# A change to a kernel

A Trainium2 kernel in raw Bass. Each change is traced through the code before it is run; then its result is given, and at the end why.

## The inputs

From the reference program:

~~~python
kernel_name = 'mk_adaln_d1_jaxref_r2_1c199f'
~~~

The reference program's inputs, by name, type and shape:

~~~text
L0_attn_x: float32 [1, 8192, 512]
L0_attn_Wq: float32 [1024, 512]
L0_attn_Wk: float32 [1024, 512]
L0_attn_Wv: float32 [1024, 512]
L0_attn_Wo: float32 [512, 1024]
L0_attn_Wg: float32 [1024, 512]
L0_attn_Wog: float32 [1024, 512]
L0_attn_Wd: float32 [16, 512]
L0_attn_bd: float32 [16]
L0_attn_norm_w: float32 [1024]
L0_ffn_W_r: float32 [512, 512]
L0_ffn_W_k: float32 [512, 512]
L0_ffn_W_v: float32 [512, 512]
L0_ffn_mu_r: float32 [512]
L0_ffn_mu_k: float32 [512]
L0_c: float32 [1, 512]
L0_wmod: float32 [512, 3072]
~~~

## The kernel

This version passes the check below. Parts that the changes do not touch are left out, as marked.

~~~python
from contextlib import ExitStack
import concourse.bass as bass
from concourse import mybir
F32 = mybir.dt.float32
F32R = mybir.dt.float32r
ALU = mybir.AluOpType
ACT = mybir.ActivationFunctionType
P = 128
DM = 512
HID = 1024
H = 16
DH = HID // H
TOK = 8192
CH = 128
NC = 2
T = NC * CH
NT = TOK // T
KD = DM // P
NP = HID // P
LN_EPS = 1e-5
RMS_EPS = 1.1920928955078125e-07
SA, CA, GA, SB, CB, GB = range(6)
def hold(eng, sem, value):
    if isinstance(value, int) and value <= 0:
        return
    eng.wait_ge(sem, value)
def signals(nc, ctx, prefix, names):
    return {n: ctx.enter_context(nc.semaphore(f"{prefix}_{n}")) for n in names.split()}
# ... lines 29 to 32 left out
def norm_parts(nc, ctx, name, sets):
    n = {"s": signals(nc, ctx, name, "x stats mv var_eps rstd xn")}
    for part, shape in (("x", [P, NC, DM]), ("stats", [P, sets, NC, 6]), ("mv", [P, sets, NC, 2]),
                        ("var_eps", [P, sets, NC]), ("rstd", [P, sets, NC])):
        n[part] = ctx.enter_context(nc.sbuf_tensor(f"{name}_norm_{part}", shape, F32))
    return n
def prepare(nc, t, jobs, name, norm=None, x_first=None, first=None):
    NS, NB = 4, 4
    is_mod = [len(job) == 2 for job in jobs]
    scales = [not m and job[1] is not None for m, job in zip(is_mod, jobs)]
    before = lambda flags, n: sum(flags[:n])
    banks_before = lambda n: 4 * (n - before(is_mod, n))
# ... lines 45 to 55 stand in the diff
            NV = 2 * KD + NP
            wd_rows = ctx.enter_context(nc.sbuf_tensor("wd_rows", [H, DM], F32))
            vec_rows = ctx.enter_context(nc.sbuf_tensor("vec_rows", [NV, P], F32))
            c_col = ctx.enter_context(nc.sbuf_tensor("c_col", [P, KD], F32))
            silu = ctx.enter_context(nc.sbuf_tensor("silu", [P, 3, KD], F32))
            wd_ps = ctx.enter_context(nc.psum_tensor("wd_ps", [P, 512], F32))
        block = ctx.enter_context(nc.Block())
        @block.sync
        def _(sp):
            for n, job in enumerate(jobs):
                if n >= NS:
                    m = n - NS
                    if scales[m]:
                        sp.wait_ge(s["scaled"], before(scales, m + 1))
                    else:
                        sp.wait_ge(s["read"], m + 1)
                sp.dma_start(stage[n % NS][:, :, :], job[0]).then_inc(loaded[n % NS], 16)
                if n == 1 and norm:
                    sp.dma_start(norm["x"][:, :, :], x_first).then_inc(norm["s"]["x"], 16)
                if n == 0 and first:
                    sp.dma_start(c_col[:, :], first["c"].rearrange("a (p t) -> (a p) t", t=KD)).then_inc(s["small"], 16)
                    sp.dma_start(wd_rows[:, :], first["wd"]).then_inc(s["small"], 16)
                    for vec, r0, rows in (("mu_r", 0, KD), ("mu_k", KD, KD), ("norm_w", 2 * KD, NP)):
                        sp.dma_start(vec_rows[r0:r0 + rows, :],
# ... lines 80 to 82 left out
        def _(pe):
            if first:
                pe.wait_ge(s["masks"], 1)
            for n, job in enumerate(jobs):
                if is_mod[n]:
                    m = before(is_mod, n)
                    pe.wait_ge(s["sum"], KD * (m + 1))
                    hold(pe, s["mod_out"], m - 1)
                    for b in range(KD):
                        last = nc.tensor.matmul(mod_ps[m % 2][:, b:b + 1], sums[:, m % 2, b * P:(b + 1) * P],
                                                t["ones"][:, 0:1], start=True, stop=True)
                    last.then_inc(s["read"], 1)
                    continue
                if scales[n]:
                    pe.wait_ge(s["scaled"], before(scales, n + 1))
                else:
                    pe.wait_ge(loaded[n % NS], 16 * (n // NS + 1))
                src = scaled if scales[n] else stage[n % NS]
                for k in range(4):
                    m = banks_before(n) + k
                    hold(pe, s["lo"], m - NB + 1)
# ... lines 104 to 106 left out
                    if k < 3:
                        last.then_inc(s["turned"], 1)
                last.then_inc(s["read"], 1)
# ... lines 110 to 116 left out
        def bank_ready(eng, n, k):
            if k < 3:
                eng.wait_ge(s["turned"], 3 * (n - before(is_mod, n)) + k + 1)
            else:
                eng.wait_ge(s["read"], n + 1)
        @block.gpsimd
        def _(pool):
            if first:
                pool.wait_ge(s["filled"], 1)
                one = t["ones"][:, :]
                nc.gpsimd.affine_select(out=t["ident"][:, :], in_=one, compare_op=ALU.is_equal, fill=0.0, base=0,
                                        pattern=[[-1, P]], channel_multiplier=1)
                nc.gpsimd.affine_select(out=t["upto"][:, :], in_=one, compare_op=ALU.is_ge, fill=0.0, base=0,
                                        pattern=[[1, P]], channel_multiplier=-1)
                nc.gpsimd.affine_select(out=t["after"][:, :], in_=one, compare_op=ALU.is_gt, fill=0.0, base=0,
                                        pattern=[[-1, P]], channel_multiplier=1).then_inc(s["masks"], 1)
            if norm:
                pool.wait_ge(norm["s"]["var_eps"], 1)
                nc.gpsimd.tensor_tensor(norm["rstd"][:, 0, :], norm["var_eps"][:, 0, :], t["minus_half"][:, 0:NC],
# ... lines 136 to 143 stand in the diff
                        pool.wait_ge(s["read"], earlier[-1] + 1)
                    for r in range(4):
                        last = nc.gpsimd.tensor_scalar(scaled[:, r, :], stage[n % NS][:, r, :], job[1][:, r:r + 1],
                                                       1.0, ALU.mult, ALU.mult)
                    last.then_inc(s["scaled"], 1)
        @block.scalar
        def _(act):
# ... lines 151 to 154 left out
            for n, job in enumerate(jobs):
                if is_mod[n]:
                    continue
                for k, (hi, _, col_scale) in enumerate(job[2]):
                    m = banks_before(n) + k
                    bank_ready(act, n, k)
                    if col_scale is None:
                        nc.scalar.copy(hi, bank[m % NB][:, :]).then_inc(s["hi"], 1)
                    else:
                        nc.scalar.activation(hi, bank[m % NB][:, :], ACT.Copy, scale=col_scale).then_inc(s["hi"], 1)
        @block.vector
        def _(dve):
            if first:
                nc.vector.memset(t["half"][:, :], 0.5)
                nc.vector.memset(t["ones"][:, :], 1.0).then_inc(s["filled"], 1)
                nc.vector.memset(t["minus_half"][:, :], -0.5)
                nc.vector.memset(t["zeros"][:, :], 0.0)
                dve.wait_ge(s["exp"], 1)
                nc.vector.tensor_scalar(silu[:, 1, :], silu[:, 0, :], 1.0, None, ALU.add).then_inc(s["one"], 1)
                dve.wait_ge(s["one"], 1)
                nc.vector.reciprocal(silu[:, 2, :], silu[:, 1, :]).then_inc(s["one"], 1)
                dve.wait_ge(s["one"], 2)
# ... lines 177 to 200 stand in the diff
                    dve.wait_ge(norm["s"]["x"], 16)
                    for c in range(NC):
                        last = nc.vector.bn_stats(norm["stats"][:, 0, c, :], norm["x"][:, c, :])
                    last.then_inc(norm["s"]["stats"], 1)
                    dve.wait_ge(norm["s"]["stats"], 1)
                    for c in range(NC):
                        last = nc.vector.bn_aggr(norm["mv"][:, 0, c, :], norm["stats"][:, 0, c, :])
                    last.then_inc(norm["s"]["mv"], 1)
                    dve.wait_ge(norm["s"]["mv"], 1)
                    nc.vector.tensor_scalar(norm["var_eps"][:, 0, :], norm["mv"][:, 0, :, 1], LN_EPS, None,
                                            ALU.add).then_inc(norm["s"]["var_eps"], 1)
                if n == 4 and norm:
                    dve.wait_ge(norm["s"]["rstd"], 1)
                    for c in range(NC):
                        nc.vector.tensor_scalar(norm["x"][:, c, :], norm["x"][:, c, :], norm["mv"][:, 0, c, 0:1],
                                                norm["rstd"][:, 0, c:c + 1], ALU.subtract,
                                                ALU.mult).then_inc(norm["s"]["xn"], 1)
                if is_mod[n]:
                    m = before(is_mod, n)
                    dve.wait_ge(loaded[n % NS], 16 * (n // NS + 1))
                    for k in range(KD):
                        rows, weight = stage[n % NS][:, k, :], t["silu_c"][:, k:k + 1]
                        if k == 0:
                            if first:
                                dve.wait_ge(s["silu"], 1)
                            nc.vector.tensor_scalar(sums[:, m % 2, :], rows, weight, None, ALU.mult).then_inc(s["sum"], 1)
                        else:
                            dve.wait_ge(s["sum"], KD * m + k)
                            nc.vector.scalar_tensor_tensor(out=sums[:, m % 2, :], in0=rows, scalar=weight, in1=sums[:, m % 2, :],
                                                           op0=ALU.mult, op1=ALU.add).then_inc(s["sum"], 1)
                    if unfinished is not None:
                        finish_mod(unfinished)
                    unfinished = n
                    continue
                if unfinished is not None:
                    finish_mod(unfinished)
                    unfinished = None
                for k, (hi, lo, col_scale) in enumerate(job[2]):
                    m = banks_before(n) + k
                    dve.wait_ge(s["hi"], m + 1)
                    if col_scale is None:
                        nc.vector.tensor_tensor(lo, bank[m % NB][:, :], hi.bitcast(F32),
                                                ALU.subtract).then_inc(s["lo"], 1)
                    else:
                        nc.vector.scalar_tensor_tensor(out=lo, in0=bank[m % NB][:, :], scalar=col_scale,
                                                       in1=hi.bitcast(F32), op0=ALU.mult,
                                                       op1=ALU.subtract).then_inc(s["lo"], 1)
                if n == 1 and first:
# ... lines 249 to 254 left out
                    nc.vector.tensor_copy(t["mu"][:, :, :],
                                          vecs[:, 0:2 * KD].rearrange("p (m k) -> p m k", m=2)).then_inc(s["mu"], 1)
                    nc.vector.tensor_copy(t["norm_w"][:, :], vecs[:, 2 * KD:])
                    dve.wait_ge(s["mu"], 1)
                    nc.vector.tensor_scalar(t["one_minus_mu"][:, :, :], t["mu"][:, :, :], -1.0, 1.0, ALU.mult, ALU.add)
KINDS = "gqk"
VZ = (512 + H) // 2
USES = [(kind, b) for b in range(4) for kind in KINDS] + [("v", b) for b in range(4)]
# ... lines 263 to 269 stand in the diff
        def ps(name, shape):
            return ctx.enter_context(nc.psum_tensor(name, shape, F32))
        x = norm["x"]
        hT = sb("hT", [P, KD, T])
        h_hi = sb("h_hi", [P, KD, T], F32R)
        h_lo = sb("h_lo", [P, KD, T], F32R)
        q = sb("q", [P, NP, T])
        kg = sb("kg", [P, NP, T])
        v = sb("v", [P, NC, HID])
        o = sb("o", [P, 2, NC, CH])
        prob = sb("prob", [P, 2, 4, CH])
# ... lines 281 to 283 left out
        state = sb("state", [P, NP, DH])
        held = sb("held", [P, 2, DH])
        mid = sb("mid", [P, 2, DH])
        kw = sb("kw", [P, NC, P])
        qg = sb("qg", [P, 2, T])
        grown = sb("grown", [P, 2, T])
        gate = sb("gate", [P, 2, T])
        stats, mv, var_eps, rstd = (norm[part][:, 0] for part in ("stats", "mv", "var_eps", "rstd"))
        zt = sb("zt", [P, 3, NC, H])
        cum_out = sb("cum_out", [2 * NC * H, CH])
        w_new = sb("w_new", [P, 4, NC * H])
# ... lines 295 to 300 stand in the diff
        psO, psN = psP[:, :, 0, :], psP[0:2 * NC * H, 0, 1, :]
# ... lines 302 to 309 stand in the diff
        grow = [ctx.enter_context(nc.semaphore(f"a_grow{n}")) for n in range(2)]
        block = ctx.enter_context(nc.Block())
        def evacuated(eng, i, u):
            if u < 0:
                i, u = i - 1, u + NU
                if isinstance(i, int) and i < 0:
                    return
            kind, b = USES[u]
            if kind == "k":
                hold(eng, s["k"], NP * i + b + 1)
            else:
                hold(eng, s["by_act"], NA * i + BY_ACT.index(USES[u]) + 1)
# ... lines 322 to 324 left out
            return NA * i + BY_ACT.index(use) + 1
        def spread_rows(sp, i, p):
            hold(sp, s["e"], NP * i + p - 3)
            sp.dma_start(cum_rows[:, p % 4, :, :].rearrange("p (h c) t -> p h (c t)", h=2),
                         cum_b[i, 0, 2 * p:2 * p + 2, :].unsqueeze(0).to_broadcast([P, 2, T])
                         ).then_inc(spread[p % 4], 16)
        def grow_rows(sp, i, p):
            hold(sp, s["qg"], NP * i + p - 1)
# ... lines 333 to 338 stand in the diff
        def sp_tile(sp, i, gla, proj, prep, opens=False):
            j = i - 1
            for p in range(NP):
# ... lines 342 to 347 stand in the diff
                    grow_rows(sp, j, p + 2)
                if p == 7 and proj:
                    sp.wait_ge(s["n_rows"], 16 * (i + 1))
                    for pair in range(4):
                        spread_rows(sp, i, pair)
                    for pair in range(2):
                        grow_rows(sp, i, pair)
                if gla and (p > 0 or not opens):
                    store_o(sp, j if p else j - 1, (p - 1) % NP)
                if p == 6 and proj:
                    sp.wait_ge(s["n_out"], i + 1)
                    sp.dma_start(cum_v[i], cum_out[:, :]).then_inc(s["n_rows"], 16)
                if p == 0 and proj:
                    sp.wait_ge(s["h_lo"], KD * (i + 1))
                    for part, h in enumerate((h_hi, h_lo)):
                        sp.dma_start(h_v[i, :, part, :, :], h[:, :, :].bitcast(F32)).then_inc(s["h_kept"], 16)
        @block.sync
# ... lines 365 to 370 stand in the diff
                sp_tile(sp, i, True, True, 2)
            sp_tile(sp, NT - 2, True, True, 1)
            sp_tile(sp, NT - 1, True, True, 0)
            sp_tile(sp, NT, True, False, 0)
            store_o(sp, NT - 1, NP - 1)
            for n in range(2):
                sp.wait_ge(store[n], 16 * NP // 2 * NT)
            sp.wait_ge(s["h_kept"], 32 * NT)
        def project(i, kind, b, pe, turns_decay=False):
# ... lines 380 to 382 left out
            for k in range(KD):
                if u == 0:
                    pe.wait_ge(s["h_lo"], KD * i + k + 1)
                if kind == "v":
                    c, at, n = (b // 2, b % 2 * VZ, VZ) if b < 4 else (b - 4, 0, 512)
                    hh, hl = (a[:, k, c * CH:(c + 1) * CH] for a in (h_hi, h_lo))
                    wh, wl = (a[:, k, at:at + n] for a in W["v0" if b < 4 else "v1"])
                    last = three_passes(nc, bank[:, 0:n], hh, hl, wh, wl, k == 0, k == KD - 1)
                else:
                    wh, wl = (a[:, k, b * P:(b + 1) * P] for a in W[kind])
# ... lines 393 to 396 left out
            last.then_inc(s["proj"], 1)
# ... lines 398 to 406 left out
        def weigh_v(pe, n, p):
            pe.wait_ge(s["prob"], n + 1)
            pe.wait_ge(s["mid"], n + 1)
            pe.wait_ge(s["held"], n + 1)
            pe.wait_ge(s["qg"], n + 1)
            hold(pe, s["o"], n)
            for c in range(NC):
                for h in range(2):
                    side = (h + c) % 2
                    nc.tensor.matmul(psO[side * DH:(side + 1) * DH, h, :], v[:, c, p * P + h * DH:p * P + (h + 1) * DH],
                                     prob[:, p % 2, 2 * h + c, :], start=True, stop=False, tile_position=(0, side * DH))
        def add_held(pe, p):
            for c, s_in in enumerate((held, mid)):
                for h in range(2):
                    r, side = slice(h * DH, (h + 1) * DH), (h + c) % 2
                    last = nc.tensor.matmul(psO[side * DH:(side + 1) * DH, h, :], s_in[r, p % 2, :],
# ... lines 423 to 432 stand in the diff
                    pe.wait_ge(s["k"], n + 1)
                    hold(pe, s["prob"], n)
                    for c in range(NC):
                        last = nc.tensor.transpose(psX[:, c, :], kg[:, p, c * CH:(c + 1) * CH], t["ident"][:, :])
                    last.then_inc(s["kT"], 1)
                if p == 6 and proj:
                    pe.wait_ge(s["g_raw"], i + 1)
                    pe.wait_ge(s["hT"], KD * (i + 2 if prep else i + 1))
                    for n3, m in enumerate(("upto", "after", "ones")):
# ... lines 442 to 444 left out
                if p == 0 and gla:
                    project(j, "v", 4, pe)
                if p > 0 and proj:
                    project(i, "g", p - 1, pe)
                if gla:
                    if p > 0 or not opens:
                        if p == 7 and proj:
                            pe.wait_ge(s["n_out"], i + 1)
                        weigh_v(pe, n - 1, (p - 1) % NP)
                    pe.wait_ge(s["kw"], n + 1)
                    hold(pe, s["state"], n)
                    pe.wait_ge(s["by_act"], act_done(j, ("q", p)))
                    pe.wait_ge(s["by_act"], act_done(j, ("v", 5 if p > 3 else 3)))
                    for c in range(NC):
                        for h in range(2):
                            r = slice(h * DH, (h + 1) * DH)
                            last = nc.tensor.matmul(psK[r, c, :], kw[:, c, r],
                                                    v[:, c, p * P + h * DH:p * P + (h + 1) * DH],
                                                    start=True, stop=True, tile_position=(0, h * DH))
                    last.then_inc(s["inc"], 1)
                    for c in range(NC):
                        for b in range(2):
                            for h in range(2):
                                r, rows = slice(h * DH, (h + 1) * DH), slice(b * DH, (b + 1) * DH)
                                last = nc.tensor.matmul(psS[rows, h, c, :], kg[r, p, c * CH + b * DH:c * CH + (b + 1) * DH],
                                                        q[r, p, c * CH:(c + 1) * CH], start=True, stop=True,
                                                        tile_position=(h * DH, b * DH))
                    last.then_inc(s["score"], 1)
                    if p > 0 or not opens:
                        add_held(pe, (p - 1) % NP)
                if p == 0 and gla:
                    project(j, "v", 5, pe)
                if p > 0 and proj:
                    project(i, "q", p - 1, pe)
                    if p == 6:
                        pe.wait_ge(s["w_new"], i + 1)
                        if gla:
                            hold(pe, s["o"], n)
                    project(i, "k", p - 1, pe, p == 6)
                if p == 4 and proj:
                    for b in range(4):
                        project(i, "v", b, pe)
            if proj:
# ... lines 488 to 501 left out
        def affine_h(act, n):
            hold(act, s["h_lo"], KD * n)
            for k in range(KD):
                act.wait_ge(s["xT"], KD * n + 2 * (k // 2) + 2)
                nc.scalar.activation(hT[:, k, :], psT[:, k, :], ACT.Identity, bias=t["mod"][:, SA, k:k + 1],
                                     scale=t["ca1"][:, k:k + 1]).then_inc(s["hT"], 1)
        def round_h(act, i):
            act.wait_ge(s["hT"], KD * (i + 1))
            hold(act, s["proj"], NU * i)
# ... lines 511 to 513 left out
        def copy_v(act, i, b):
            bank = psJ[USES.index(("v", b)) % 2]
            act.wait_ge(s["proj"], proj_done(i, ("v", b)))
            hold(act, s["gla"], NP * (i - 1) + (4 if b < 4 else 8))
# ... lines 518 to 524 left out
            last.then_inc(s["by_act"], 1)
        def copy_g(act, i, b):
            act.wait_ge(s["proj"], proj_done(i, ("g", b)))
            hold(act, s["k"], NP * i + b - 1)
            nc.scalar.activation(gate[:, b % 2, :], psJ[USES.index(("g", b)) % 2][:, 0:T], ACT.Tanh,
                                 scale=0.5).then_inc(s["by_act"], 1)
# ... lines 531 to 535 left out
        def copy_q(act, i, b):
            act.wait_ge(s["proj"], proj_done(i, ("q", b)))
            hold(act, s["score"], NP * (i - 1) + b + 1)
            hold(act, s["qg"], NP * (i - 1) + b + 1)
            nc.scalar.copy(q[:, b, :], psJ[USES.index(("q", b)) % 2][:, 0:T]).then_inc(s["by_act"], 1)
        def turn_decay(act, i):
            act.wait_ge(s["cum"], i + 1)
            hold(act, s["cur"], i)
# ... lines 544 to 546 left out
        def keep_state(act, j, p):
            n = NP * j + p
            hold(act, s["state"], n + 1 - NP)
            hold(act, s["gla"], n - 1)
            nc.scalar.copy(held[:, p % 2, :], state[:, p, :]).then_inc(s["held"], 1)
        def copy_o(act, n, p, j):
            act.wait_ge(s["gla"], n + 1)
            hold(act, store[p % 2], 16 * (NP // 2 * j + p // 2))
            nc.scalar.copy(o[:, p % 2, :, :], psO[:, :, :]).then_inc(s["o"], 1)
        def act_tile(act, i, gla, proj, prep, opens=False):
            j = i - 1
            for p in range(NP):
                n = NP * j + p
                if gla:
                    act.wait_ge(s["mask"], n + 1)
                    hold(act, s["gla"], n - 1)
                    if p == 0:
                        act.wait_ge(s["cur"], i)
                    for c in range(NC):
                        for h in range(2):
                            last = nc.scalar.activation(prob[:, p % 2, 2 * h + c, :], cum_rows[:, p % 4, 2 * h + c, :], ACT.Exp,
# ... lines 568 to 570 left out
                    if p == 6 and proj:
# ... lines 572 to 574 left out
                if p > 0 and proj:
# ... lines 576 to 578 left out
                if gla and (p > 0 or not opens):
                    copy_o(act, n - 1, (p - 1) % NP, j if p else j - 1)
                if p == 0 and gla:
                    copy_v(act, j, 4)
                if p == 0 and proj:
                    round_h(act, i)
                if p > 0 and proj:
                    copy_q(act, i, p - 1)
                if p == 4 and proj:
                    for b in range(4):
                        copy_v(act, i, b)
                if p == 6 and proj and not gla:
                    turn_decay(act, i)
                if p == (2 if gla else 5) and prep:
                    affine_h(act, i + 1)
            if proj:
# ... lines 595 to 597 left out
        def _(act):
            affine_h(act, 0)
            act.wait_ge(s["zero"], 1)
# ... lines 601 to 608 left out
        def norm_stats(dve, n):
# ... lines 610 to 619 left out
            nc.vector.tensor_scalar(var_eps[:, :], mv[:, :, 1], LN_EPS, None, ALU.add).then_inc(s["var_eps"], 1)
        def norm_x(dve, n):
            dve.wait_ge(s["rstd"], n + 1)
            for c in range(NC):
                nc.vector.tensor_scalar(x[:, c, :], x[:, c, :], mv[:, c, 0:1], rstd[:, c:c + 1], ALU.subtract,
                                        ALU.mult).then_inc(s["xn"], 1)
# ... lines 626 to 629 left out
        def gate_k(dve, i, b):
            dve.wait_ge(s["by_act"], act_done(i, ("g", b)))
            dve.wait_ge(s["proj"], proj_done(i, ("k", b)))
            hold(dve, s["score"], NP * (i - 1) + b + 1)
            nc.vector.scalar_tensor_tensor(out=kg[:, b, :], in0=gate[:, b % 2, :], scalar=1.0,
                                           in1=psJ[USES.index(("k", b)) % 2][:, 0:T], op0=ALU.add,
                                           op1=ALU.mult).then_inc(s["k"], 1)
        def grow_q(dve, j, p):
            n = NP * j + p
            dve.wait_ge(s["by_act"], act_done(j, ("q", p)))
            dve.wait_ge(grow[p % 2], 16 * (NP // 2 * j + p // 2 + 1))
# ... lines 641 to 650 stand in the diff
                                            t["bd"][:, :].unsqueeze(1).to_broadcast([P, NC, H]),
                                            ALU.add).then_inc(s["zb"], 1)
                    dve.wait_ge(s["zb"], i + 1)
                    nc.vector.scalar_tensor_tensor(out=zt[:, 2, :, :], in0=zt[:, 1, :, :], scalar=-1.0,
                                                   in1=zt[:, 1, :, :], op0=ALU.mult, op1=ALU.min).then_inc(s["softin"], 1)
                if gla:
                    if p == 0:
                        dve.wait_ge(s["cur"], i)
                    dve.wait_ge(s["kT"], n + 1)
                    hold(dve, s["inc"], n)
                    nc.vector.tensor_tensor(
                        kw[:, :, :].rearrange("p c (h d) -> p c h d", h=2),
                        psX.rearrange("p c (h d) -> p c h d", h=2),
                        w_cur[:, 2, :, 2 * p:2 * p + 2].unsqueeze(3).to_broadcast([P, NC, 2, DH]),
                        ALU.mult).then_inc(s["kw"], 1)
                    grow_q(dve, j, p)
                    dve.wait_ge(s["score"], n + 1)
                    dve.wait_ge(s["held"], n + 1)
                    nc.vector.scalar_tensor_tensor(out=mid[:, p % 2, :], in0=state[:, p, :], scalar=w_all[:, 0, p:p + 1],
                                                   in1=psK[:, 0, :], op0=ALU.mult, op1=ALU.add).then_inc(s["mid"], 1)
                    dve.wait_ge(s["mid"], n + 1)
                    nc.vector.scalar_tensor_tensor(out=state[:, p, :], in0=mid[:, p % 2, :], scalar=w_all[:, 1, p:p + 1],
                                                   in1=psK[:, 1, :], op0=ALU.mult, op1=ALU.add).then_inc(s["state"], 1)
                    dve.wait_ge(s["e"], n + 1)
                    nc.vector.tensor_tensor(prob[:, p % 2, :, :].rearrange("p (h c) t -> p h c t", h=2),
                                            prob[:, p % 2, :, :].rearrange("p (h c) t -> p h c t", h=2), psS, ALU.mult).then_inc(s["prob"], 1)
                if p == 0 and proj:
                    for k in range(KD):
                        rest_h(dve, i, k)
                if p == 5 and proj:
                    dve.wait_ge(s["l"], i + 1)
                    nc.vector.scalar_tensor_tensor(out=zt[:, 0, :, :], in0=zt[:, 1, :, :], scalar=0.0, in1=zt[:, 2, :, :],
                                                   op0=ALU.max, op1=ALU.add).then_inc(s["soft"], 1)
                    dve.wait_ge(s["soft"], i + 1)
                    nc.vector.tensor_scalar(g_raw[:, :].rearrange("p (h c) -> p c h", c=NC), zt[:, 0, :, :], -1.0, None,
                                            ALU.mult).then_inc(s["g_raw"], 1)
                if p == 6 and proj:
# ... lines 688 to 690 left out
                if p == 0 and not gla:
# ... lines 692 to 697 left out
                if p > 0 and proj:
                    gate_k(dve, i, p - 1)
            if proj:
                dve.wait_ge(s["w_new"], i + 1)
                hold(dve, s["state"], NP * i)
# ... lines 703 to 706 left out
                nc.vector.tensor_copy(w_cur[:, :, :, :], w_new[:, 0:3, :].rearrange("p a (h c) -> p a c h", c=NC)).then_inc(s["cur"], 1)
                gate_k(dve, i, NP - 1)
        @block.vector
        def _(dve):
            nc.vector.memset(state[:, :, :], 0.0).then_inc(s["zero"], 1)
            dve.wait_ge(s["zero"], 1)
# ... lines 713 to 722 left out
        def mask_rows(pool, i, p, fill):
            pool.wait_ge(spread[p % 4], 16 * (NP // 4 * i + p // 4 + 1))
            hold(pool, s["mask"], NP * i + p)
            nc.gpsimd.tensor_tensor(tick[:, 1:2], t["zeros"][:, :], t["zeros"][:, :], ALU.mult)
            nc.gpsimd.affine_select(out=cum_rows[:, p % 4, :, :], in_=cum_rows[:, p % 4, :, :], compare_op=ALU.is_ge,
                                    fill=fill, base=0, pattern=[[0, 4], [1, CH]],
                                    channel_multiplier=-1).then_inc(s["mask"], 1)
        def pool_tile(pool, i, gla, proj, prep, fill):
            j = i - 1
            for p in range(NP):
                if gla:
                    mask_rows(pool, j, p, fill)
                if p == 0 and not gla:
# ... lines 736 to 748 left out
def output_pass(nc, t, W, x_v, o_v, h_v, out_v):
    with ExitStack() as ctx:
        def sb(name, shape, dt=F32):
            return ctx.enter_context(nc.sbuf_tensor(name, shape, dt))
        def ps(name, shape):
            return ctx.enter_context(nc.psum_tensor(name, shape, F32))
# ... lines 755 to 759 left out
        og = sb("og", [P, 2, 2, T])
# ... lines 761 to 787 left out
        s = signals(nc, ctx, "b", "xb ol hl og sg sq sum4 sum2 sum1 ss ve3 rstd3 z zh zl wo x1 "
                 "st2 mv2 ve2 rstd2 xn2 xT2 h2 prev mixr xr_hi xr prevk mixk xk_hi xk last rr rs kt relu k2 ka_hi ka "
                 "kv fin1 fin keep store zero")
        block = ctx.enter_context(nc.Block())
        def load_h(sp, i):
            for part, h in enumerate((h_hi, h_lo)):
                sp.dma_start(h[:, :, :].bitcast(F32), h_v[i, :, part, :, :]).then_inc(s["hl"], 16)
        def load_o(sp, i):
            for h in range(2):
                for side in range(2):
                    c = (h + side) % 2
                    sp.dma_start(o[h * DH:(h + 1) * DH, :, c * CH:(c + 1) * CH],
                                 o_v[i, side * DH:(side + 1) * DH, :, h, :]).then_inc(s["ol"], 16)
        def sp_tile(sp, i, att, ffn, prep):
            j = i - 1
            if att:
                hold(sp, s["keep"], i)
                sp.dma_start(x1[:, :, :], x_v[i]).then_inc(s["xb"], 16)
            if prep:
                sp.wait_ge(s["og"], 4 * (i + 1))
# ... lines 808 to 845 left out
        def pe_tile(pe, i, att, ffn, prep, behind=False):
# ... lines 847 to 849 left out
            if att:
                pe.wait_ge(s["hl"], 32 * (i + 1))
                for n in range(4):
# ... lines 853 to 856 left out
                    for b in range(2 * n, 2 * n + 2):
                        for k in range(KD):
                            wh, wl = (a[:, k, b * P:(b + 1) * P] for a in W["og"])
                            last = three_passes(nc, psG[n % 2][:, b % 2 * T:(b % 2 + 1) * T], wh, wl, h_hi[:, k, :],
                                                h_lo[:, k, :], k == 0, k == KD - 1)
                    last.then_inc(s["og"], 1)
            if ffn and behind:
                turn_x2(pe, j)
            if att:
                pe.wait_ge(s["sum1"], i + 1)
                hold(pe, s["fin1"], NC * j)
                for c in range(NC):
                    last = nc.tensor.matmul(psR[0][:, c:c + 1], sq[:, 0, c * CH:(c + 1) * CH], t["ones"][:, 0:1],
# ... lines 870 to 872 left out
                for c in range(NC):
                    ready = [(2 * n, pe, s["zl"], 4 * i + n + 1) for n in range(4)]
                    rows_product(psW[c], z_hi, z_lo, W["o"], c, 0, NP, ready if c == 0 else ()).then_inc(s["wo"], 1)
            if ffn:
# ... lines 877 to 880 left out
                for c in range(NC):
                    rows_product(psR[c], ra_hi, ra_lo, W["r"], c, 0, KD).then_inc(s["rr"], 1)
            if ffn:
# ... lines 884 to 886 left out
                for n in range(KD):
                    for k in range(KD):
                        wh, wl = (a[:, k, n * P:(n + 1) * P] for a in W["k2"])
# ... lines 890 to 893 left out
                for c in range(NC):
                    ready = [(k, pe, s["ka"], KD * j + k + 1) for k in range(KD)]
                    rows_product(psR[c], ra_hi, ra_lo, W["v2"], c, 0, KD, ready if c == 0 else ()).then_inc(s["kv"], 1)
# ... lines 897 to 904 left out
        def act_tile(act, i, att, ffn, prep):
# ... lines 906 to 909 left out
            if att:
# ... lines 911 to 915 left out
                for n in range(4):
                    act.wait_ge(s["og"], 4 * i + n + 1)
                    hold(act, s["z"], 4 * i + n - 1)
                    nc.scalar.activation(og[:, n % 2, :, :], psG[n % 2][:, :].rearrange("p (b t) -> p b t", b=2),
# ... lines 920 to 925 left out
            if ffn:
                hold(act, s["last"], j + 1)
                for k in range(KD):
                    act.wait_ge(s["xT2"], KD * j + 2 * (k // 2) + 2)
                    nc.scalar.activation(h2[:, k, 1:T + 1], psT[:, k, :], ACT.Identity, bias=t["mod"][:, SB, k:k + 1],
                                         scale=t["cb1"][:, k:k + 1]).then_inc(s["h2"], 1)
# ... lines 932 to 936 left out
            if ffn:
                for n in range(KD):
# ... lines 939 to 942 left out
                    nc.scalar.activation(relu[:, n % 2, 1, :], relu[:, n % 2, 0, :], ACT.Square).then_inc(s["k2"], 1)
        @block.scalar
        def _(act):
            act.wait_ge(s["zero"], 1)
# ... lines 947 to 952 left out
        def row_stats(dve, n):
# ... lines 954 to 962 left out
            nc.vector.tensor_scalar(var_eps[:, 0, :], mv[:, :, 1], LN_EPS, None, ALU.add).then_inc(s["ve2"], 1)
        def norm_second(dve, n):
            dve.wait_ge(s["rstd2"], n + 1)
            hold(dve, s["xT2"], KD * n)
            for c in range(NC):
                nc.vector.tensor_scalar(x2n[:, c, :], x1[:, c, :], mv[:, c, 0:1], rstd[:, 0, c:c + 1],
                                        ALU.subtract, ALU.mult).then_inc(s["xn2"], 1)
        def shift_mix(dve, j, m, hi, lo, s_prev, s_mix, s_hi, s_lo):
            for k in range(KD):
                last = nc.vector.tensor_scalar(prev[:, k, :], h2[:, k, 0:T], t["one_minus_mu"][:, m, k:k + 1], None,
                                               ALU.mult)
            last.then_inc(s_prev, 1)
            dve.wait_ge(s_prev, j + 1)
            for k in range(KD):
                last = nc.vector.scalar_tensor_tensor(out=mix[:, k, :], in0=h2[:, k, 1:T + 1],
                                                      scalar=t["mu"][:, m, k:k + 1], in1=prev[:, k, :],
                                                      op0=ALU.mult, op1=ALU.add)
            last.then_inc(s_mix, 1)
            dve.wait_ge(s_mix, j + 1)
            nc.vector.tensor_copy(hi[:, :, :], mix[:, :, :]).then_inc(s_hi, 1)
            dve.wait_ge(s_hi, j + 1)
            nc.vector.tensor_tensor(lo[:, :, :], mix[:, :, :], hi[:, :, :].bitcast(F32), ALU.subtract).then_inc(s_lo, 1)
# ... lines 985 to 988 left out
        def dve_tile(dve, i, att, ffn, prep):
            j = i - 1
            if att:
                dve.wait_ge(s["sq"], 2 * (i + 1))
                for n in range(4):
                    cols = o[:, 2 * n:2 * n + 2, :]
                    dve.wait_ge(s["sg"], 4 * i + n + 1)
                    nc.vector.tensor_tensor(cols, cols, og[:, n % 2, :, :], ALU.mult).then_inc(s["z"], 1)
# ... lines 997 to 1000 left out
                nc.vector.tensor_scalar(var_eps[:, 1, :], psR[0][:, 0:NC], 1.0 / HID, RMS_EPS, ALU.mult,
                                        ALU.add).then_inc(s["ve3"], 1)
# ... lines 1003 to 1010 left out
                nc.vector.tensor_copy(h2[:, :, 0:1], h2[:, :, T:T + 1]).then_inc(s["last"], 1)
            if att:
                dve.wait_ge(s["rstd3"], i + 1)
                dve.wait_ge(s["xb"], 16 * (i + 1))
                for c in range(NC):
                    dve.wait_ge(s["wo"], NC * i + c + 1)
                    nc.vector.scalar_tensor_tensor(out=x1[:, c, :], in0=psW[c][:, :], scalar=rstd[:, 1, c:c + 1],
                                                   in1=x1[:, c, :], op0=ALU.mult, op1=ALU.add).then_inc(s["x1"], 1)
                dve.wait_ge(s["x1"], NC * (i + 1))
                row_stats(dve, i)
            if ffn:
                dve.wait_ge(s["rr"], NC * (j + 1))
                for n in range(KD):
                    dve.wait_ge(s["k2"], KD * j + n + 1)
# ... lines 1025 to 1030 left out
            if ffn:
                for c in range(NC):
                    dve.wait_ge(s["kv"], NC * j + c + 1)
                    nc.vector.tensor_tensor(r[:, c, :], psR[c][:, :], r[:, c, :], ALU.mult).then_inc(s["fin1"], 1)
                    dve.wait_ge(s["fin1"], NC * j + c + 1)
                    nc.vector.tensor_tensor(r[:, c, :], x1_old[:, c, :], r[:, c, :], ALU.add).then_inc(s["fin"], 1)
# ... lines 1037 to 1040 left out
        def _(dve):
            nc.vector.memset(h2[:, :, 0:1], 0.0).then_inc(s["zero"], 1)
            dve.wait_ge(s["zero"], 1)
# ... lines 1044 to 1054 left out
        def pool_tile(pool, i, att, ffn, prep):
            if att:
                pool.wait_ge(s["sq"], 2 * (i + 1))
                nc.gpsimd.tensor_tensor(sq[:, 0:4, :], sq[:, 0:4, :], sq[:, 4:8, :], ALU.add).then_inc(s["sum4"], 1)
                pool.wait_ge(s["sum4"], i + 1)
                nc.gpsimd.tensor_tensor(sq[:, 0:2, :], sq[:, 0:2, :], sq[:, 2:4, :], ALU.add).then_inc(s["sum2"], 1)
                pool.wait_ge(s["sum2"], i + 1)
                nc.gpsimd.tensor_tensor(sq[:, 0, :], sq[:, 0, :], sq[:, 1, :], ALU.add).then_inc(s["sum1"], 1)
# ... lines 1063 to 1071 left out
def adaln_gla_block(nc, x, wq, wk, wv, wo, wg, wog, wd, bd, norm_w, w_r, w_k, w_v, mu_r, mu_k, c, wmod, out):
    o_dram = nc.dram_tensor("o_dram", (NT, P, NP, T), F32).ap()
    x_v = x.rearrange("a (i c p) d -> (a i) p c d", c=NC, p=CH)
    out_v = out.rearrange("a (i c p) d -> (a i) p c d", c=NC, p=CH)
    cum_dram = nc.dram_tensor("cum_dram", (NT, 2 * NC * H, CH), F32).ap()
    cum_v = cum_dram
    cum_b = cum_dram.rearrange("i (a h c) t -> i a h (c t)", a=2, c=NC)
    h_dram = nc.dram_tensor("h_dram", (NT, P, 2, KD * T), F32).ap()
    h_v = h_dram.rearrange("i p a (k t) -> i p a k t", k=KD)
    o_v = o_dram.rearrange("i p b (c t) -> i p b c t", c=NC)
    with ExitStack() as ctx:
        t = {}
        for name, shape, dt in (
            ("ones", [P, P], F32), ("ident", [P, P], F32), ("upto", [P, P], F32), ("after", [P, P], F32),
            ("zeros", [P, 1], F32), ("minus_half", [P, 4], F32), ("bd", [P, H], F32),
            ("mu", [P, 2, KD], F32), ("one_minus_mu", [P, 2, KD], F32), ("norm_w", [P, NP], F32),
            ("silu_c", [P, KD], F32), ("mod", [P, 6, KD], F32), ("ca1", [P, KD], F32), ("cb1", [P, KD], F32),
            ("ga", [P, KD], F32), ("gb", [P, KD], F32),
            ("half", [P, 1], F32),
        ):
            t[name] = ctx.enter_context(nc.sbuf_tensor(f"c_{name}", shape, dt))
        small = {"c": c, "wd": wd, "bd": bd, "mu_r": mu_r, "mu_k": mu_k, "norm_w": norm_w}
        wmod_v = wmod.rearrange("(p t) (v n) -> v p t n", t=KD, v=6)
        def pair(ctx2, name, blocks, width):
            return [ctx2.enter_context(nc.sbuf_tensor(f"w_{name}_{part}", [P, blocks, width], F32R))
                    for part in ("hi", "lo")]
        def rows(w, n):
            return w.rearrange("(n r p) d -> n p r d", r=4, p=P)[n]
        with ExitStack() as first:
            W = {name: pair(first, name, KD, HID) for name in "qgk"}
            W["v0"] = pair(first, "v0", KD, 512 + H)
            norm = norm_parts(nc, first, "an", 1)
            first.enter_context(nc.sbuf_tensor("a_filler", [P, 8], F32))
            W["v1"] = pair(first, "v1", KD, 512)
            t["wd_hi"], t["wd_lo"] = (a[:, :, 512:512 + H] for a in W["v0"])
            jobs = []
            for name, w in (("q", wq), ("g", wg), ("k", wk), ("v", wv)):
                for n in range(2):
                    half = t["half"][:, 0:1] if name == "k" else None
                    into, at = (W[f"v{n}"], 0) if name == "v" else (W[name], n * 512)
                    cols = [(*(a[:, k, at:at + 512] for a in into), half) for k in range(KD)]
                    jobs.append((rows(w, n), None, cols))
# ... lines 1114 to 1120 stand in the diff
                W[name] = pair(second, name, KD, DM)
            cols = {name: [(*(a[:, k, :] for a in W[name]), None) for k in range(KD)] for name in ("r", "k2", "v2")}
            og, o = [], []
            for n in range(2):
                og.append((rows(wog, n), None, [(*(a[:, k, n * 512:(n + 1) * 512] for a in W["og"]), None)
                                                for k in range(KD)]))
# ... lines 1127 to 1135 stand in the diff
        "L0_attn_bd", "L0_attn_norm_w", "L0_ffn_W_r", "L0_ffn_W_k", "L0_ffn_W_v", "L0_ffn_mu_r", "L0_ffn_mu_k", "L0_c",
        "L0_wmod"]
def kernel(**inputs):
    import numpy as _np
    import concourse.bacc as _bacc
    from concourse import mybir as _mybir
    from concourse.bass_utils import run_bass_kernel_spmd as _run
# ... lines 1143 to 1152 left out
~~~

## The check

Each version is built for the chip and then run in the instruction-level simulator with its race detector on. The run must end, and the outputs must be finite and agree with the reference within bounds. A version can fail by a data race, a semaphore race, a deadlock, NaN or inf, wrong values, a read of memory that it has not written, or a refusal by the build. The simulator fills memory that was never written with NaN and refuses most reads of bytes that still belong to an earlier tile.

## Change 1, to the kernel above

~~~diff
--- before.py
+++ after.py
@@ -45,11 +45,10 @@
     with ExitStack() as ctx:
         stage = [ctx.enter_context(nc.sbuf_tensor(f"{name}_stage{n}", [P, 4, 512], F32)) for n in range(NS)]
         scaled = ctx.enter_context(nc.sbuf_tensor(f"{name}_scaled", [P, 4, 512], F32))
-        sign = ctx.enter_context(nc.sbuf_tensor(f"{name}_sign", [P, 4, KD], F32))
         sums = ctx.enter_context(nc.sbuf_tensor(f"{name}_sums", [P, 2, 512], F32))
         bank = [ctx.enter_context(nc.psum_tensor(f"{name}_ps{n}", [P, 512], F32)) for n in range(NB)]
         mod_ps = [ctx.enter_context(nc.psum_tensor(f"{name}_mod{n}", [P, 512], F32)) for n in range(2)]
-        s = signals(nc, ctx, name, "turned hi lo scaled read sum mod_out gate step "
+        s = signals(nc, ctx, name, "turned hi lo scaled read sum mod_out "
                     "small filled masks exp one silu wd wd_hi mu")
         loaded = [ctx.enter_context(nc.semaphore(f"{name}_loaded{n}")) for n in range(NS)]
         if first:
@@ -136,8 +135,6 @@
                                         ALU.pow).then_inc(norm["s"]["rstd"], 1)
             for n, job in enumerate(jobs):
                 if scales[n]:
-                    if before(scales, n) == 0:
-                        pool.wait_ge(s["gate"], sum(1 for m, q in zip(is_mod, jobs) if m and q[1] in (GA, GB)))
                     pool.wait_ge(loaded[n % NS], 16 * (n // NS + 1))
                     earlier = [m for m in range(n) if scales[m]]
                     if earlier:
@@ -177,24 +174,11 @@
                 nc.vector.tensor_tensor(t["silu_c"][:, :], c_col[:, :], silu[:, 2, :], ALU.mult).then_inc(s["silu"], 1)
             def finish_mod(n):
                 v, m = jobs[n][1], before(is_mod, n)
-                gates = sum(1 for mod, job in zip(is_mod[:n], jobs) if mod and job[1] in (GA, GB))
                 dve.wait_ge(s["read"], n + 1)
                 nc.vector.tensor_copy(t["mod"][:, v, :], mod_ps[m % 2][:, 0:KD]).then_inc(s["mod_out"], 1)
                 dve.wait_ge(s["mod_out"], m + 1)
-                g = t["mod"][:, v, :]
-                if v in (CA, CB):
-                    nc.vector.tensor_scalar(t["ca1" if v == CA else "cb1"][:, :], g, 1.0, None, ALU.add)
-                if v in (GA, GB):
-                    nc.vector.tensor_scalar(sign[:, 0, :], g, 0.0, 2.0, ALU.is_ge, ALU.mult)
-                    nc.vector.scalar_tensor_tensor(out=sign[:, 1, :], in0=g, scalar=-1.0, in1=g, op0=ALU.mult,
-                                                   op1=ALU.max).then_inc(s["step"], 1)
-                    dve.wait_ge(s["step"], 2 * gates + 1)
-                    nc.vector.tensor_scalar(sign[:, 2, :], sign[:, 1, :], 0.25, None, ALU.max)
-                    nc.vector.tensor_scalar(sign[:, 3, :], sign[:, 0, :], -1.0, None, ALU.add).then_inc(s["step"], 1)
-                    dve.wait_ge(s["step"], 2 * gates + 2)
-                    nc.vector.tensor_tensor(t["ga" if v == GA else "gb"][:, :], sign[:, 2, :], sign[:, 3, :],
-                                            ALU.mult).then_inc(s["gate"], 1)
-                    dve.wait_ge(s["gate"], gates + 1)
+                if v == CA:
+                    nc.vector.tensor_scalar(t["ca1"][:, :], t["mod"][:, v, :], 1.0, None, ALU.add)
             unfinished = None
             for n, job in enumerate(jobs):
                 if n == 2 and norm:
@@ -263,7 +247,8 @@
 USES += [(kind, b) for b in range(4, NP) for kind in KINDS] + [("v", 4), ("v", 5)]
 BY_ACT = [u for u in USES if u[0] != "k"]
 NU, NA = len(USES), len(BY_ACT)
-def attention_pass(nc, t, W, norm, x_v, o_v, h_v, cum_v, cum_b):
+MODS = (GA, GB, SB, CB)
+def attention_pass(nc, t, W, norm, wmod_v, x_v, o_v, h_v, cum_v, cum_b):
     with ExitStack() as ctx:
         def sb(name, shape, dt=F32):
             return ctx.enter_context(nc.sbuf_tensor(name, shape, dt))
@@ -295,6 +280,9 @@
         w_cur = sb("w_cur", [P, 3, NC, H])
         w_all = sb("w_all", [P, NC, NP])
         tick = sb("tick", [P, 2])
+        m_rows = sb("m_rows", [P, KD, 512])
+        m_sums = sb("m_sums", [P, 512])
+        sign = sb("sign", [P, 4, KD])
         psB = ps("psB", [P, 2, 4, CH])
         psS, psX, psK = psB[:, :, 0:2, :], psB[:, 0, 2:4, :], psB[:, 1, 2:4, 0:DH]
         psP = ps("psP", [P, 2, 4, CH])
@@ -302,8 +290,9 @@
         psJ = [ps(f"psJ{n}", [P, 512]) for n in range(2)]
         psT = ps("psT", [P, KD, T])
         psC = psT[:, 1, NC * H:4 * NC * H]
+        psM = psP[:, 1, 2, 0:KD]
         s = signals(nc, ctx, "a", "xT hT h_hi h_lo h_kept zb softin e1 l soft g_raw cum w_new n_turned n_out n_rows "
-                 "cur proj by_act k e mask score prob kT kw inc mid state held qg gla o zero")
+                 "m_rows m_sum m_read m_out gate cur proj by_act k e mask score prob kT kw inc mid state held qg gla o zero")
         s.update(norm["s"])
         store = [ctx.enter_context(nc.semaphore(f"a_store{n}")) for n in range(2)]
         spread = [ctx.enter_context(nc.semaphore(f"a_spread{n}")) for n in range(4)]
@@ -333,6 +322,9 @@
             sp.dma_start(grown[:, p % 2, :],
                          cum_b[i, 1, 2 * p:2 * p + 2, :].unsqueeze(1).to_broadcast([2, DH, T])
                          ).then_inc(grow[p % 2], 16)
+        def load_mod(sp, m):
+            hold(sp, s["m_sum"], KD * m)
+            sp.dma_start(m_rows[:, :, :], wmod_v[MODS[m]]).then_inc(s["m_rows"], 16)
         def store_o(sp, j, p):
             sp.wait_ge(s["o"], NP * j + p + 1)
             sp.dma_start(o_v[j, :, p, :, :], o[:, p % 2, :, :]).then_inc(store[p % 2], 16)
@@ -342,6 +334,8 @@
                 if p == 1 and prep > 1:
                     sp.wait_ge(s["xT"], KD * (i + 2))
                     sp.dma_start(x[:, :, :], x_v[i + 2]).then_inc(s["x"], 16)
+                if not gla and 1 < p <= len(MODS):
+                    load_mod(sp, p - 1)
                 if gla and p + 4 < NP:
                     spread_rows(sp, j, p + 4)
                 if gla and p + 2 < NP:
@@ -365,6 +359,7 @@
         def _(sp):
             sp.wait_ge(s["xT"], KD)
             sp.dma_start(x[:, :, :], x_v[1]).then_inc(s["x"], 16)
+            load_mod(sp, 0)
             sp_tile(sp, 0, False, True, 2)
             sp_tile(sp, 1, True, True, 2, True)
             with sp.Fori(2, NT - 2) as i:
@@ -423,10 +418,19 @@
                                             qg[r, p % 2, c * CH:(c + 1) * CH], start=False, stop=True,
                                             tile_position=(h * DH, side * DH))
             last.then_inc(s["gla"], 1)
+        def finish_mod(pe, m):
+            pe.wait_ge(s["m_sum"], KD * (m + 1))
+            hold(pe, s["m_out"], m)
+            for b in range(KD):
+                last = nc.tensor.matmul(psM[:, b:b + 1], m_sums[:, b * P:(b + 1) * P], t["ones"][:, 0:1],
+                                        start=True, stop=True)
+            last.then_inc(s["m_read"], 1)
         def pe_tile(pe, i, gla, proj, prep, opens=False):
             j = i - 1
             for p in range(NP):
                 n = NP * j + p
+                if not gla and 1 < p <= len(MODS) + 1:
+                    finish_mod(pe, p - 2)
                 if p == (1 if gla else 4) and prep:
                     turn_x(pe, i + 1)
                 if gla:
@@ -641,10 +645,43 @@
             hold(dve, s["gla"], n - 1)
             nc.vector.tensor_tensor(qg[:, p % 2, :], q[:, p, :], grown[:, p % 2, :],
                                     ALU.mult).then_inc(s["qg"], 1)
+        def weigh_mod(dve, m):
+            dve.wait_ge(s["m_rows"], 16 * (m + 1))
+            hold(dve, s["m_read"], m)
+            for k in range(KD):
+                rows, weight = m_rows[:, k, :], t["silu_c"][:, k:k + 1]
+                if k == 0:
+                    nc.vector.tensor_scalar(m_sums[:, :], rows, weight, None, ALU.mult).then_inc(s["m_sum"], 1)
+                else:
+                    dve.wait_ge(s["m_sum"], KD * m + k)
+                    nc.vector.scalar_tensor_tensor(out=m_sums[:, :], in0=rows, scalar=weight, in1=m_sums[:, :],
+                                                   op0=ALU.mult, op1=ALU.add).then_inc(s["m_sum"], 1)
+        def keep_mod(dve, m):
+            v, g = MODS[m], t["mod"][:, MODS[m], :]
+            dve.wait_ge(s["m_read"], m + 1)
+            nc.vector.tensor_copy(g, psM).then_inc(s["m_out"], 1)
+            dve.wait_ge(s["m_out"], m + 1)
+            if v == CB:
+                nc.vector.tensor_scalar(t["cb1"][:, :], g, 1.0, None, ALU.add)
+            if v in (GA, GB):
+                nc.vector.tensor_scalar(sign[:, 0, :], g, 0.0, 2.0, ALU.is_ge, ALU.mult)
+                nc.vector.scalar_tensor_tensor(out=sign[:, 1, :], in0=g, scalar=-1.0, in1=g, op0=ALU.mult,
+                                               op1=ALU.max).then_inc(s["gate"], 1)
+                dve.wait_ge(s["gate"], 3 * m + 1)
+                nc.vector.tensor_scalar(sign[:, 2, :], sign[:, 1, :], 0.25, None, ALU.max)
+                nc.vector.tensor_scalar(sign[:, 3, :], sign[:, 0, :], -1.0, None, ALU.add).then_inc(s["gate"], 1)
+                dve.wait_ge(s["gate"], 3 * m + 2)
+                nc.vector.tensor_tensor(t["ga" if v == GA else "gb"][:, :], sign[:, 2, :], sign[:, 3, :],
+                                        ALU.mult).then_inc(s["gate"], 1)
+                dve.wait_ge(s["gate"], 3 * m + 3)
         def dve_tile(dve, i, gla, proj, prep, opens=False):
             j = i - 1
             for p in range(NP):
                 n = NP * j + p
+                if not gla and 1 < p <= len(MODS) + 1:
+                    keep_mod(dve, p - 2)
+                if not gla and 0 < p <= len(MODS):
+                    weigh_mod(dve, p - 1)
                 if p == 5 and proj:
                     dve.wait_ge(s["by_act"], act_done(i, ("v", 3)))
                     nc.vector.tensor_tensor(zt[:, 1, :, :], zt[:, 0, :, :],
@@ -1114,7 +1151,7 @@
                 if name == "g":
                     jobs += [(wmod_v[v], v) for v in (SA, CA)]
             prepare(nc, t, jobs, "p", norm, x_v[0], small)
-            attention_pass(nc, t, W, norm, x_v, o_v, h_v, cum_v, cum_b)
+            attention_pass(nc, t, W, norm, wmod_v, x_v, o_v, h_v, cum_v, cum_b)
         with ExitStack() as second:
             W = {"og": pair(second, "og", KD, HID), "o": pair(second, "o", NP, DM)}
             for name in ("r", "k2", "v2"):
@@ -1127,9 +1164,8 @@
                 o.append((wo.rearrange("(r p) (n d) -> n p r d", p=P, n=2)[n], t["ga"],
                           [(*(a[:, 4 * n + k, :] for a in W["o"]), t["norm_w"][:, 4 * n + k:4 * n + k + 1])
                            for k in range(4)]))
-            mod = {v: (wmod_v[v], v) for v in (GA, GB, SB, CB)}
-            jobs = [mod[GA], mod[GB], og[0], o[0], og[1], o[1], mod[SB], mod[CB],
-                    (rows(w_v, 0), t["gb"], cols["v2"]), (rows(w_r, 0), None, cols["r"]), (rows(w_k, 0), None, cols["k2"])]
+            jobs = [og[0], o[0], og[1], o[1], (rows(w_v, 0), t["gb"], cols["v2"]), (rows(w_r, 0), None, cols["r"]),
+                    (rows(w_k, 0), None, cols["k2"])]
             prepare(nc, t, jobs, "s")
             output_pass(nc, t, W, x_v, o_v, h_v, out_v)
 _INS = ["L0_attn_x", "L0_attn_Wq", "L0_attn_Wk", "L0_attn_Wv", "L0_attn_Wo", "L0_attn_Wg", "L0_attn_Wog", "L0_attn_Wd",
~~~

### Trace

1. The hunks, in order.
   - `prepare`: SBUF `sign` and semaphores `gate`, `step` go.
   - Pool: the `gate` wait before the first scaled job goes.
   - `finish_mod` in `prepare`: keeps only the `CA` case.
   - `MODS = (GA, GB, SB, CB)`, and `wmod_v` is passed to `attention_pass`.
   - New SBUF: `m_rows` [P,4,512], `m_sums` [P,512], `sign` [P,4,4].
   - New PSUM view: `psM = psP[:, 1, 2, 0:KD]`.
   - New semaphores: `m_rows m_sum m_read m_out gate`.
   - SP: `load_mod`, called at m=0 before tile 0 and at p=2..4 of the non-gla tile.
   - PE: `finish_mod` at p=2..5.
   - DVE: `keep_mod` at p=2..5 and `weigh_mod` at p=1..4.
   - Second pass: the four mod jobs leave `jobs`.

2. Does SBUF still hold the pass? Bytes per partition:
   - Weights: q, g, k 98304; v0 16896; v1 16384. Sum 131584.
   - Constants: 2048 + 360 = 2408. Norm 4176, filler 32. Running sum 138200.
   - Attention tiles: h tensors 12288; q, kg, v 24576; o 2048; prob 4096; `cum_rows` as indexed (4×4×128) 8192; state 2048; held and mid 1024; kw 1024; qg, grown, gate 6144; the small ones from `zt` to `tick` 1864. Sum 63304.
   - `g_raw`, inferred from its use, adds 128. Total before: 201632.
   - Growth is 8192 + 2048 + 64 = 10304, giving 211936.

   The Trainium skill's SBUF page leaves about 208 KiB (212992) after the descriptor scratch. About 1056 bytes stay free, less whatever else lines 281 to 283 declare and padding. The printed lines give no overflow.

3. Does `psM` share bytes or a bank with something live? `psP` is 4 KiB, so index 1 is its second bank, and `psM` sits in quarter 2 of that bank. `psO` takes quarter 0 of both banks, and `psN` is in bank 0. In tile 0 `gla` is False, so `weigh_v` and `add_held` do not run. DVE reads `psM` only after `m_read >= m + 1`, and PE rewrites it only after `m_out >= m`. Each column is one matmul with `start=True, stop=True`, so cleared bits lose no partial sum. Later, `weigh_v` waits on `prob`, which DVE raises after the last `keep_mod`. No conflict appears here.

4. Semaphore counts and the reuse of `m_sums`. `weigh_mod(m)` waits for `m_rows` 16, 32, 48, 64. Load m is issued only after `m_sum >= 4m`, which DVE reaches only past its wait for 16m, so two loads never overlap in flight on that semaphore. `m_sum` runs 1..4, 5..8, 9..12, 13..16; each later k waits for 4m+k. The k=0 overwrite waits for `m_read >= m`. `gate` runs 1,2,3 for GA (m=0) and 4,5,6 for GB (m=1), matching `3 * m + 1`, `+ 2`, `+ 3`. These counts agree.

5. Are the removed waits needed in the second pass? The pool reads `t["ga"]` and `t["gb"]` there, and both are now written inside the attention block, which is an earlier block. `t["mod"]` columns SB and CB and `cb1` are also written before `output_pass`. `affine_h` reads column SA, whose bytes are disjoint from GA, GB, SB and CB. `silu_c` comes from the first `prepare`. The data has a writer in every case.

6. Can the new chain progress against each engine's order in tile 0? Each engine's block is followed from `i=0, gla=False, proj=True, prep=2`. SP:
   - `sp.wait_ge(s["xT"], KD)` waits for 4, then comes the load of `x_v[1]`, then `load_mod(sp, 0)`.
   - p=0: waits `h_lo >= 4` and stores h.
   - p=1: `if p == 1 and prep > 1` holds, so `sp.wait_ge(s["xT"], KD * (i + 2))` waits for 8.
   - p=2: only now `load_mod(sp, 1)`, which would wait for `m_sum >= 4`.

7. Who raises `xT` from 4 to 8? `affine_h(act, n)` waits for `KD * n + 2 * (k // 2) + 2`, so four increments belong to each turned tile and values 5 to 8 belong to tile 1. The turn of tile 1 is on PE: `if p == (1 if gla else 4) and prep: turn_x(pe, i + 1)`. With `gla` False this is p=4. The body of `turn_x` is left out, but the consumer counts and SP's opening wait for 4 fix its unit.

8. What must PE pass before p=4?
   - p=2: `finish_mod(pe, 0)` waits `m_sum >= 4`. Load 0 was issued before the tile, DVE weighs m=0 at p=1, so this passes.
   - p=3: `finish_mod(pe, 1)` executes `pe.wait_ge(s["m_sum"], KD * (m + 1))`, a wait for 8.

   The increments 5 to 8 come from `weigh_mod(dve, 1)` at DVE's p=2, which first executes `dve.wait_ge(s["m_rows"], 16 * (m + 1))`, a wait for 32. Value 32 needs `load_mod(sp, 1)`.

9. Is there any escape from this? `load_mod(sp, 1)` stands at SP's p=2, behind SP's wait for `xT >= 8` at p=1. That needs PE's p=4, which stands behind PE's p=3 wait for `m_sum >= 8`. That needs DVE past `m_rows >= 32`, which needs SP. The cycle is SP → PE → DVE → SP. A wait blocks later instructions of its own stream, and the three streams are each in program order. Before the change PE had no wait on mod rows, so it reached p=4 without SP passing p=1. `finish_mod` sits above `turn_x` within an iteration too, though the block already occurs one iteration earlier. An early call to turn tile 1 would have to hide in the omitted lines, and would duplicate the printed p=4 call and upset the four-per-tile count.

10. The loop end is sound on its own: m=3 would load at p=4, be weighed at p=4 and finish at p=5. It is never reached. Only load 0 completes: `m_rows` stays at 16, `m_sum` at 4 and `xT` at 4, independent of timing.

11. Weighing. Space is narrow but no printed sum exceeds the limit; PSUM placement, counts and the gate handover all hold. The circular wait of step 9 occurs on every schedule in tile 0. The forecast is a run that stops with SP, PE and DVE waiting on each other.

Verdict before the run: it deadlocks (chance of passing: 3 in 100).

### Result

The version deadlocked.

~~~text
DeadlockException: Deadlock detected!
simulate(): machine quiescent with 8 timeline(s) still parked — deadlock:
  Core 0: DVE waits for SP, SP waits for PE, PE waits for DVE.
  The program has branches, so an instruction said to be still to come may never run.
  Core 0: DVE is stuck at I-5587 (EventSemaphore, just before kernel.py:654): a_m_rows (Sem142) is 16 and must be >= 32. SP I-483 (DMACopy, kernel.py:327) would add 16, but comes 1 instruction after I-481, where SP is stuck; 2 more instructions would add to it.
  Core 0: SP is stuck at I-481 (DMACopy, kernel.py:336): a_xT (Sem126) is 4 and must be >= 8. PE I-1067 (Matmult, kernel.py:399) would add 1, but comes 48 instructions after I-1014, where PE is stuck; 15 more instructions would add to it.
  Core 0: PE is stuck at I-1014 (EventSemaphore, just before kernel.py:425): a_m_sum (Sem143) is 4 and must be >= 8. DVE I-5588 (TensorScalarPtr, kernel.py:654) would add 1, but comes 1 instruction after I-5587, where DVE is stuck; 11 more instructions would add to it.
  Core 0: ACT is stuck at I-4476 (EventSemaphore, just before kernel.py:533): a_proj (Sem148) is 6 and must be >= 7. PE I-1031 (Matmult, kernel.py:32) would add 1, but comes 16 instructions after I-1014, where PE is stuck; 143 more instructions would add to it.
  Core 0: PL is stuck at I-6618 (TensorTensor, kernel.py:759): an_var_eps (Sem103) is 2 and must be >= 3. DVE I-5641 (TensorScalarPtr, kernel.py:624) would add 1, but comes 31 instructions after I-5587, where DVE is stuck; 2 more inst
~~~

## Trying a fix

Step 9 found this cycle: SP holds at `a_xT` 4 of 8, PE at `a_m_sum` 4 of 8, DVE at `a_m_rows` 16 of 32. Loads 1 and 2 must precede SP's `xT` wait; placing it after load 3 clears all mod waits.

~~~diff
--- before.py
+++ after.py
@@ -332,9 +332,9 @@
             j = i - 1
             for p in range(NP):
-                if p == 1 and prep > 1:
+                if not gla and 1 < p <= len(MODS):
+                    load_mod(sp, p - 1)
+                if p == (1 if gla else len(MODS)) and prep > 1:
                     sp.wait_ge(s["xT"], KD * (i + 2))
                     sp.dma_start(x[:, :, :], x_v[i + 2]).then_inc(s["x"], 16)
-                if not gla and 1 < p <= len(MODS):
-                    load_mod(sp, p - 1)
                 if gla and p + 4 < NP:
                     spread_rows(sp, j, p + 4)
~~~

Load m waits only for `m_sum` 4m, reached by DVE at p=m, so PE reaches `turn_x` at p=4 and `xT` reaches 8. Counts and space stay. The new risk is a left-out DVE wait for the second tile's `x` before `weigh_mod(dve, 2)`; the message's instruction distances put those statistics likely at p=4, after all mod weighing. A race hidden by the deadlock remains possible. Chance of passing: 87 in 100.

The patched version passed the check.

The run confirms that placing the `xT` wait after load 3 lets tile 0 finish; the patched version was not run on a chip. The patch cures the fault and keeps all of the change. No overlap is given up: load 3 is held only by `m_sum >= 12`, which PE also needs in `finish_mod(pe, 2)` ahead of `turn_x`. The try named the wrong tile: the second tile's load, `x_v[1]`, stands before tile 0 and is not moved, and the load that moves is the third tile's, `x_v[2]`. The message agrees, as `an_var_eps` already stands at 2 and Pool waits for 3. The forecast's remark on where the statistics stand was a guess at left-out lines. The pass shows only that DVE's wait for the third tile's `x` does not stand before `weigh_mod(dve, 2)`, since that would close another cycle; the exact place stays open.

## Why change 1 failed

The rule is from the code and the message: a wait blocks everything behind it in its engine's stream. Before the change PE's way to `turn_x` held no wait on mod rows, so SP's early `xT` wait was harmless. A chip would hang too; the Trainium skill's page on debugging hangs lists an unsatisfiable set of semaphore waits as a cause (not run).

The trace in hindsight. The forecast was right, by the real cause. Steps 6 to 9 decided it, and the message shows the values that step 10 gave. The patched version moved only SP's order and passed, which also bears out steps 4 and 10 on the counts and the loop end.

The space sum recounts to 201632 + 10304 = 211936, leaving roughly 1,000 of about 208 KiB. It rested on an inferred `g_raw` and on left-out lines 281 to 283; that the failing version reached the simulator settles that the build accepted it.

Steps 7 and 9 relied on the unprinted body of `turn_x`; the message confirms that a PE matmul behind the stuck wait would raise `xT`.

To carry over. When a new chain of loads, weighing and matmuls is threaded through existing per-step loops, place each new load against the older waits in its issuer's stream, and check whether the increment such a wait needs now lies behind a direct or indirect consumer of that load on another engine.
